# Stage 3 edge aggregation: single-buffered edge inputs, one-hot matrix and sum bank, per-group index tiles, and a one-tile loop

A Trainium2 kernel in raw Bass, reviewed for correctness before it was run.

## The reference

~~~python
import numpy as np
import jax
import jax.numpy as jnp
def _softmax(x, axis=-1):
    return jax.nn.softmax(x, axis=axis)
def _gelu(x):
    return jax.nn.gelu(x, approximate=True)
def _silu(x):
    return jax.nn.silu(x)
def _sigmoid(x):
    return jax.nn.sigmoid(x)
def _layernorm(x, axis=-1, eps=1e-05):
    m = jnp.mean(x, axis=axis, keepdims=True)
    v = jnp.var(x, axis=axis, keepdims=True)
    return (x - m) / jnp.sqrt(v + eps)
def _scatter_add(tgt, idx, src, axis=0):
    return tgt.at[idx].add(src)
def _segment_sum(src, seg, n):
    return jax.ops.segment_sum(src, seg, n)
kernel_name = 'mk_gnn_ffn_d1_gnn_r8_6ed4af'
def setup_inputs(seed: int=0):
    np.random.seed(seed)
    _w = jnp.asarray
    def _rec_inputs():
        import jax
        import jax.numpy as jnp
        _gk = jax.random.key(seed)
        x = -0.0003713 + 1 * jax.random.normal(jax.random.fold_in(_gk, 1), (6250, 256), jnp.float32)
        _s = jax.random.randint(jax.random.fold_in(_gk, 2), (100000,), 0, 6250, jnp.int32)
        _d = jax.random.randint(jax.random.fold_in(_gk, 3), (100000,), 0, 6250, jnp.int32)
        _loop = jnp.arange(6250, dtype=jnp.int32)
        src = jnp.concatenate([_s, _d, _loop])
        dst = jnp.concatenate([_d, _s, _loop])
        _o = jnp.argsort(dst, stable=True)
        src = src[_o]
        dst = dst[_o]
        return (x, src, dst)
    x, src, dst = _rec_inputs()
    def _L0_gnn_setup():
        import jax, jax.numpy as jnp
        import numpy as np
        N = 6250
        E = 50000
        IN_DIM = 256
        H = 8
        D = 32
        LN_EPS = 1e-05
        key = jax.random.key(seed)
        k_x, k_e, k_w, k_a = jax.random.split(key, 4)
        x = jax.random.normal(k_x, (N, IN_DIM), dtype=jnp.float32)
        edge_index = jax.random.randint(k_e, (2, E), 0, N, dtype=jnp.int32)
        w_lim = np.sqrt(6.0 / (IN_DIM + H * D)) * np.sqrt(2.0)
        W = jax.random.uniform(k_w, (IN_DIM, H * D), minval=-w_lim, maxval=w_lim, dtype=jnp.float32)
        a_lim = np.sqrt(6.0 / (2 * D + 1))
        k_as, k_ad = jax.random.split(k_a)
        a_src = jnp.broadcast_to(jax.random.uniform(k_as, (1, D), minval=-a_lim, maxval=a_lim, dtype=jnp.float32), (H, D)).copy()
        a_dst = jnp.broadcast_to(jax.random.uniform(k_ad, (1, D), minval=-a_lim, maxval=a_lim, dtype=jnp.float32), (H, D)).copy()
        gamma = jnp.ones((H * D,), dtype=jnp.float32)
        beta = jnp.zeros((H * D,), dtype=jnp.float32)
        return {'x': x, 'edge_index': edge_index, 'W': W, 'a_src': a_src, 'a_dst': a_dst, 'gamma': gamma, 'beta': beta}
    _L0_gnn_all = _L0_gnn_setup()
    _L0_gnn_in = {k: v for k, v in _L0_gnn_all.items() if k in ('W', 'a_src', 'a_dst', 'gamma', 'beta')}
    del _L0_gnn_all
    def _L0_ffn_setup():
        import jax, jax.numpy as jnp
        import numpy as np
        B, S, H, F, E, K = (8, 512, 256, 512, 16, 2)
        EPS = 1e-05
        key = jax.random.key(seed)
        ks = jax.random.split(key, 9)
        sc = 0.02
        return {'x': jax.random.normal(ks[0], (B, S, H), dtype=jnp.float32), 'gate_w': jax.random.normal(ks[1], (H, E), dtype=jnp.float32) * sc, 'gate_b': jnp.zeros((E,), dtype=jnp.float32), 'w1': jax.random.normal(ks[2], (E, H, F), dtype=jnp.float32) * sc, 'b1': jnp.zeros((E, F), dtype=jnp.float32), 'w2': jax.random.normal(ks[3], (E, F, H), dtype=jnp.float32) * sc, 'b2': jnp.zeros((E, H), dtype=jnp.float32), 'gamma': jnp.ones((H,), dtype=jnp.float32), 'beta': jnp.zeros((H,), dtype=jnp.float32)}
    _L0_ffn_all = _L0_ffn_setup()
    _L0_ffn_in = {k: v for k, v in _L0_ffn_all.items() if k in ('gate_w', 'gate_b', 'w1', 'b1', 'w2', 'b2', 'gamma', 'beta')}
    del _L0_ffn_all
    return {'x': x, 'src': src, 'dst': dst, 'L0_gnn_W': _L0_gnn_in['W'], 'L0_gnn_a_src': _L0_gnn_in['a_src'], 'L0_gnn_a_dst': _L0_gnn_in['a_dst'], 'L0_gnn_gamma': _L0_gnn_in['gamma'], 'L0_gnn_beta': _L0_gnn_in['beta'], 'L0_ffn_gate_w': _L0_ffn_in['gate_w'], 'L0_ffn_gate_b': _L0_ffn_in['gate_b'], 'L0_ffn_w1': _L0_ffn_in['w1'], 'L0_ffn_b1': _L0_ffn_in['b1'], 'L0_ffn_w2': _L0_ffn_in['w2'], 'L0_ffn_b2': _L0_ffn_in['b2'], 'L0_ffn_gamma': _L0_ffn_in['gamma'], 'L0_ffn_beta': _L0_ffn_in['beta']}
def reference(x, src, dst, L0_gnn_W, L0_gnn_a_src, L0_gnn_a_dst, L0_gnn_gamma, L0_gnn_beta, L0_ffn_gate_w, L0_ffn_gate_b, L0_ffn_w1, L0_ffn_b1, L0_ffn_w2, L0_ffn_b2, L0_ffn_gamma, L0_ffn_beta):
    import jax
    import jax.numpy as jnp
    def _L0_gnn_ref(x, edge_index, W, a_src, a_dst, gamma, beta):
        import jax, jax.numpy as jnp
        import numpy as np
        N = 6250
        E = 50000
        IN_DIM = 256
        H = 8
        D = 32
        LN_EPS = 1e-05
        n = x.shape[0]
        src, dst = (edge_index[0], edge_index[1])
        hh = (x @ W).reshape(n, H, D)
        s_src = jnp.einsum('nhd,hd->nh', hh, a_src)
        s_dst = jnp.einsum('nhd,hd->nh', hh, a_dst)
        scores = jax.nn.leaky_relu(s_src[src] + s_dst[dst], negative_slope=0.2)
        m = jax.ops.segment_max(scores, dst, num_segments=n)
        e = jnp.exp(scores - m[dst])
        denom = jax.ops.segment_sum(e, dst, num_segments=n)
        alpha = e / denom[dst]
        msgs = hh[src] * alpha[:, :, None]
        out = jax.ops.segment_sum(msgs, dst, num_segments=n).reshape(n, H * D)
        out = out + x
        mu = jnp.mean(out, axis=-1, keepdims=True)
        var = jnp.mean(jnp.square(out - mu), axis=-1, keepdims=True)
        out = (out - mu) / jnp.sqrt(var + LN_EPS) * gamma + beta
        return jax.nn.elu(out)
    def _L0_ffn_ref(x, gate_w, gate_b, w1, b1, w2, b2, gamma, beta):
        import jax, jax.numpy as jnp
        import numpy as np
        B, S, H, F, E, K = (8, 512, 256, 512, 16, 2)
        EPS = 1e-05
        gate_logits = x @ gate_w + gate_b
        topk_vals, topk_idx = jax.lax.top_k(gate_logits, K)
        topk_w = jax.nn.softmax(topk_vals, axis=-1)
        h = jax.nn.relu(jnp.einsum('bsh,ehf->bsef', x, w1) + b1)
        expert_out = jnp.einsum('bsef,efh->bseh', h, w2) + b2
        sel = jnp.take_along_axis(expert_out, topk_idx[:, :, :, None], axis=2)
        moe = jnp.sum(topk_w[..., None] * sel, axis=2)
        y = x + moe
        mu = jnp.mean(y, axis=-1, keepdims=True)
        var = jnp.var(y, axis=-1, keepdims=True)
        return (y - mu) / jnp.sqrt(var + EPS) * gamma + beta
    edge_index = jnp.stack([src, dst])
    x = x + _L0_gnn_ref(_layernorm(x, axis=-1), edge_index, L0_gnn_W, L0_gnn_a_src, L0_gnn_a_dst, L0_gnn_gamma, L0_gnn_beta)
    x = x + _L0_ffn_ref(_layernorm(x, axis=-1)[None], L0_ffn_gate_w, L0_ffn_gate_b, L0_ffn_w1, L0_ffn_b1, L0_ffn_w2, L0_ffn_b2, L0_ffn_gamma, L0_ffn_beta)[0]
    return x
_drawn_inputs = setup_inputs
def setup_inputs(seed=0):
    import zlib
    import numpy as np
    out = dict(_drawn_inputs(seed))
    spreads = {'L0_gnn_gamma': (1.0, 0.2),
     'L0_gnn_beta': (0.0, 0.1),
     'L0_ffn_gate_b': (0.0, 0.318),
     'L0_ffn_b1': (0.0, 0.8),
     'L0_ffn_b2': (0.0, 0.296),
     'L0_ffn_gamma': (1.0, 0.2),
     'L0_ffn_beta': (0.0, 0.1)}
    factors = {}
    for name, (base, spread) in spreads.items():
        noise = np.random.default_rng([zlib.crc32(name.encode()), seed]).standard_normal(out[name].shape)
        drawn = base * np.exp(spread * noise) if base else spread * noise
        out[name] = jnp.asarray(drawn.astype(out[name].dtype))
    for name, factor in factors.items():
        out[name] = (out[name] * factor).astype(out[name].dtype)
    return out
~~~

## The kernel before

This version passed the check below.

Parts that the change does not touch are left out, as marked.

~~~python
from contextlib import ExitStack
import concourse.bass as bass
import numpy as np
from concourse import mybir
F32 = mybir.dt.float32
BF16 = mybir.dt.bfloat16
I32 = mybir.dt.int32
I16 = mybir.dt.int16
U32 = mybir.dt.uint32
ALU = mybir.AluOpType
ACT = mybir.ActivationFunctionType
AX = mybir.AxisListType
P = 128
N, D = 6250, 256
E = 206250
HEADS, HD = 8, 32
TILES = (N + P - 1) // P
LAST = N - (TILES - 1) * P
FULL = TILES - 1
ROW = D + 2 * HEADS
SUM = D + HEADS
PROJ = D + 2 * HEADS
GRP = 7
NGRP = TILES // GRP
CHUNKS = (E + P - 1) // P
CB = (CHUNKS + P - 1) // P
CFULL = E // P
CREST = E - CFULL * P
EPAD = CB * P * P
NODST = 9999.0
NEVER = 20000.0
WCH = 34
WIN = WCH * P
GROUPS = (9, 9, 8, 8)
GSTART = (0, 9, 18, 26)
GMAX = max(GROUPS)
NG = len(GROUPS)
SPLIT = 3
ROWSTEPS = 8
QUAD = 4
SLOPE = 0.2
IBLK = 1024
SEGS = 2 * TILES + 1
MAXSTEPS = TILES * (CHUNKS + 1) + QUAD
IBLKS = MAXSTEPS // IBLK + 2
EPS = 1e-5
EXPERTS, FF = 16, 512
KD, KF = D // P, FF // P
CAP = (N + P - 1) // P * P + P
PADROWS = EXPERTS * CAP
PADFFN = PADROWS + 2 * P
MAXFFN = 2 * N // P + EXPERTS
FFN_BODY = 4
FFN_LAG = 3
FFN_AHEAD = 3
FFN_SPARE = FFN_LAG + FFN_BODY + FFN_AHEAD
DROWS = PADFFN + FFN_SPARE * P
FFN_LIST = 128
FFN_TILES = MAXFFN + FFN_LAG + FFN_BODY
MINFFN = 2 * N // P
SAFE = 60.0
FAR = 1e30
# ... lines 63 to 78 left out
def build(nc, x, src, dst, W, a_src, a_dst, gamma, beta, gate_w, gate_b, w1, b1, w2, b2, fgamma, fbeta, out, stage=9):
    ctx = ExitStack()
    with ctx:
        def sb(name, shape, dt=F32):
            return ctx.enter_context(nc.sbuf_tensor(name, shape, dt))
        def sem(name):
            return ctx.enter_context(nc.semaphore(name))
        ctx.enter_context(nc.allow_non_contiguous_dma(reason="small constants"))
        table = nc.dram_tensor("table", [TILES * P, ROW], F32).ap()
        schedule = nc.dram_tensor("schedule", [IBLKS * IBLK // ROWSTEPS, 2 * ROWSTEPS], I32).ap()
        src_pad = nc.dram_tensor("src_pad", [EPAD], I32).ap()
        dst_pad = nc.dram_tensor("dst_pad", [EPAD], I32).ap()
        dst_half = nc.dram_tensor("dst_half", [EPAD], I16).ap()
        dispatched = nc.dram_tensor("dispatched", [DROWS, D], F32).ap()
        expert_out = nc.dram_tensor("expert_out", [FFN_TILES * P, D], F32).ap()
# ... lines 94 to 109 left out
        def right(name, shape):
            return weights.enter_context(nc.sbuf_tensor(name, shape, F32, side="right"))
        with ExitStack() as graph:
            def gsb(name, shape, dt=F32):
                return graph.enter_context(nc.sbuf_tensor(name, shape, dt))
            acc = gsb("acc", [P, TILES, SUM])
            with ExitStack() as edge:
                def esb(name, shape, dt=F32):
                    return edge.enter_context(nc.sbuf_tensor(name, shape, dt))
# ... lines 119 to 152 left out
def stage1(nc, x, src, dst, W, a_src, a_dst, table, src_pad, dst_pad, dst_half, x_all, acc, ident, node_iota, node_id,
           neg_first, mean_var, rstd, nmr, norms, dst_tab, src_sc, lo_f, lo_i, chunk_range, unsorted, expert_out,
           zeroed):
    with ExitStack() as ctx:
        def sb(name, shape, dt=F32):
            return ctx.enter_context(nc.sbuf_tensor(name, shape, dt))
        def pb(name, shape, dt=F32):
            return ctx.enter_context(nc.psum_tensor(name, shape, dt))
        def sem(name):
            return ctx.enter_context(nc.semaphore(name))
# ... lines 163 to 229 left out
        def _(sp):
            sp.wait_ge(edges_clear, 1)
            for i, e in enumerate((src, dst)):
                sp.dma_start(edges_i[:, i, 0:CB - 1, :],
                              e[0:(CB - 1) * P * P].rearrange("(b p e) -> p b e", p=P, e=P)).then_inc(edges_in, 16)
                lo = (CB - 1) * P * P
                sp.dma_start(edges_i[0:CFULL % P, i, CB - 1, :],
                              e[lo:CFULL * P].rearrange("(p e) -> p e", e=P)).then_inc(edges_in, 16)
                sp.dma_start(edges_i[CFULL % P:CFULL % P + 1, i, CB - 1, 0:CREST],
                              e[CFULL * P:E].rearrange("(p e) -> p e", p=1)).then_inc(edges_in, 16)
            sp.dma_start(next_i[:, 0:CB - 1, :],
                         dst[1:(CB - 1) * P * P + 1].rearrange("(b p e) -> p b e", p=P, e=P)).then_inc(edges_in, 16)
            lo = (CB - 1) * P * P + 1
            sp.dma_start(next_i[0:CFULL % P, CB - 1, :],
                         dst[lo:CFULL * P + 1].rearrange("(p e) -> p e", e=P)).then_inc(edges_in, 16)
            sp.dma_start(next_i[CFULL % P:CFULL % P + 1, CB - 1, 0:CREST - 1],
                         dst[CFULL * P + 1:E].rearrange("(p e) -> p e", p=1)).then_inc(edges_in, 16)
            sp.wait_ge(x_clear, 1)
            for g in range(NGRP):
                t0 = g * GRP
                nt = GRP if g < NGRP - 1 else GRP - 1
                sp.dma_start(x_all[:, t0:t0 + nt, :],
                             x[t0 * P:(t0 + nt) * P, :].rearrange("(t p) d -> p t d", p=P)).then_inc(x_in[g], 16)
            sp.dma_start(x_all[0:LAST, FULL, :], x[FULL * P:N, :]).then_inc(x_in[NGRP - 1], 16)
            sp.wait_ge(edges_in, 144)
            sp.dma_start(src_pad.rearrange("(b p e) -> p b e", p=P, e=P), edges_i[:, 0, :, :]).then_inc(edges_out, 16)
            sp.dma_start(dst_pad.rearrange("(b p e) -> p b e", p=P, e=P), edges_i[:, 1, :, :]).then_inc(edges_out, 16)
            sp.wait_ge(half_ready, 1)
            sp.dma_start(dst_half.rearrange("(b p e) -> p b e", p=P, e=P), dst_h[:, :, :]).then_inc(edges_out, 16)
            for it in range(1):
                for k in range(GRP):
                    sp.wait_ge(rows_ready, k + 1)
                    sp.dma_start(table[k * P:(k + 1) * P, 0:D], rows[:, k, :]).then_inc(rows_out[k], 16)
            with sp.Fori(1, NGRP) as it:
                for k in range(GRP):
                    sp.wait_ge(rows_ready, it * GRP + (k + 1))
                    sp.dma_start(table[bass.ds(it * (GRP * P) + k * P, P), 0:D], rows[:, k, :]).then_inc(rows_out[k], 16)
            sp.wait_ge(acc_zero, 1)
            sp.dma_start(expert_out[MINFFN * P:FFN_TILES * P, :].rearrange("(t p) d -> p t d", p=P),
# ... lines 269 to 298 left out
        def _(act):
# ... lines 300 to 312 left out
            def norm(k, g, first):
                if not first:
                    act.wait_ge(xn_tr, g - (GRP - 1))
                act.activation(xn[:, k, :], one(x_all[:, bass.ds(g, 1), :]), ACT.Identity,
                               bias=nmr[:, bass.ds(g, 1)], scale=rstd[:, bass.ds(g, 1)]).then_inc(xn_ready, 1)
            def group(g0, first):
                norm(0, g0, first)
                for k in range(GRP):
# ... lines 321 to 330 left out
        def _(dve):
            link = Chain(dve, dve_chain)
            dve.memset(x_all[:, FULL, :], 0.0).then_inc(x_clear, 1)
            dve.memset(edges_i[:, 0, CB - 1, :], 0)
            dve.memset(next_i[:, CB - 1, :], int(NODST))
# ... lines 336 to 338 left out
            for a in range(2):
                for q in range(4):
                    for s in range(2):
                        dve.tensor_copy(a_blk[q * HD:(q + 1) * HD, a, s * HEADS + 4 * a + q:s * HEADS + 4 * a + q + 1],
                                        a_col[q * HD:(q + 1) * HD, s, a:a + 1]).then_inc(a_blk_ready, 1)
            dve.wait_ge(edges_in, 144)
            dve.tensor_copy(dst_h[:, :, :], edges_i[:, 1, :, :]).then_inc(half_ready, 1)
            link(dve.tensor_copy(dst_f[:, :, :], edges_i[:, 1, :, :]))
# ... lines 347 to 405 left out
            def tile(k, g, first):
# ... lines 407 to 411 left out
                dve.tensor_copy(dst_tab[:, bass.ds(g, 1), 0:HEADS].rearrange("p a d -> p (a d)"),
                                ps_h[k % 2][:, SUM:PROJ]).then_inc(rows_ready, 1)
            for k in range(GRP):
                tile(k, k, True)
# ... lines 416 to 419 left out
        def _(pe):
# ... lines 421 to 450 left out
            def project(k, g, first):
# ... lines 452 to 457 left out
                last.then_inc(proj_done, 1)
            def group(g0, first):
                turn(0, g0, first)
                for k in range(GRP):
# ... lines 462 to 471 left out
def stage2(nc, table, schedule, zeroed, src_sc, dst_tab, lo_f, chunk_range, unsorted, neg_first, neg_main, counts,
           seg_max):
    with ExitStack() as ctx:
        def sb(name, shape, dt=F32):
            return ctx.enter_context(nc.sbuf_tensor(name, shape, dt))
        def sem(name):
            return ctx.enter_context(nc.semaphore(name))
        S = SEGS
        B = SEGS + 1
        K = IBLK // P
# ... lines 482 to 517 left out
        def _(pool):
# ... lines 519 to 523 left out
            pool.memset(turn[:, 0:1], 0.0).then_inc(iotas, 1)
            pool.memset(turn[:, TILES:TILES + 1], -float(FULL)).then_inc(iotas, 1)
            pool.memset(turn[:, TILES + 1:TILES + 2], 0.0).then_inc(iotas, 1)
            pool.memset(turn[:, S:B], 0.0).then_inc(iotas, 1)
# ... lines 528 to 609 left out
        def _(sp):
            sp.wait_ge(scores_ready, 1)
            sp.dma_start(table.rearrange("(t p) c -> p t c", p=P)[:, :, D:ROW], scores[:, :, :]).then_inc(scores_out, 16)
            sp.wait_ge(counts_ready, 3)
            blocks = sp.value_load(counts[0:1, 1:2], min_val=1, max_val=IBLKS)
# ... lines 615 to 621 left out
class Steps:
    def __init__(self, nc, ctx, name, schedule, src_pad, dst_pad):
        def sb(what, shape, dt=F32):
            return ctx.enter_context(nc.sbuf_tensor(f"{what}_{name}", shape, dt))
        def sem(what):
            return nc.alloc_semaphore(name=f"{what}_{name}")
# ... lines 628 to 632 left out
    def place(self, q, k):
        return (q & (ROWSTEPS // QUAD - 1)) * QUAD + k
    def tile(self, eng, q, k):
        return eng.value_load(self.row[0:1, bass.ds(self.place(q, k) + ROWSTEPS, 1)], min_val=0, max_val=TILES - 1)
    def fetch(self, sp, q):
# ... lines 638 to 640 left out
        for k in range(QUAD):
            pos = sp.value_load(self.row[0:1, bass.ds(self.place(q, k), 1)], min_val=0, max_val=E)
            for to, of in ((self.src_i, self.src_pad), (self.dst_i, self.dst_pad)):
                sp.dma_start(to[:, k:k + 1], of[bass.ds(pos, P)].rearrange("(p e) -> p e", e=1)).then_inc(self.edges_in, 16)
        sp.wait_ge(self.done, q * QUAD + QUAD)
        sp.sem_inc(self.sp_turn, 1)
def bounds(nc, table, schedule, src_pad, dst_pad, ident, node_iota, neg_first, dst_tab, dst_split, counts, seg_max):
    with ExitStack() as ctx:
        def sb(name, shape, dt=F32):
            return ctx.enter_context(nc.sbuf_tensor(name, shape, dt))
        def pb(name, shape, dt=F32):
            return ctx.enter_context(nc.psum_tensor(name, shape, dt))
        def sem(name):
            return nc.alloc_semaphore(name=name)
# ... lines 655 to 677 left out
        block = ctx.enter_context(nc.Block())
        def step_count(eng):
            return eng.value_load(counts[0:1, 2:3], min_val=0, max_val=MAXSTEPS // QUAD + 1)
        @block.sync
# ... lines 682 to 688 left out
        def _(pool):
            steps = step_count(pool)
            with pool.If(steps > 0):
                with pool.Fori(0, steps) as it:
                    pool.wait_ge(each.edges_in, it * (32 * QUAD) + 32 * QUAD)
                    pool.sem_inc(pool_turn, 1)
                    for k in range(QUAD):
                        pool.indirect_dma_start(gat[:, k, :], None, table,
                                                bass.IndirectOffsetOnAxis(ap=each.src_i[:, k:k + 1], axis=0)).then_inc(landed[k], 16)
        @block.tensor
        def _(pe):
            steps = step_count(pe)
            with pe.If(steps > 0):
                pe.wait_ge(ones_ready, 1)
                with pe.Fori(0, steps) as it:
                    for k in range(QUAD):
                        n = it * QUAD + k + 1
                        pe.wait_ge(hot_ready, n)
                        pe.transpose(ps_hot[:, 0:P], hot[:, :], ident[:, :]).then_inc(hot_tr, 1)
                        pe.wait_ge(diag_ready, n)
                        for q in range(2):
# ... lines 710 to 714 left out
        def _(dve):
# ... lines 716 to 718 left out
            with dve.If(steps > 0):
                def heads(v):
                    return v.unsqueeze(1).to_broadcast([P, HEADS // 2, P])
                def step(it, k):
                    n = it * QUAD + k + 1
                    tile = each.tile(dve, it, k)
                    link(dve.tensor_scalar(rel[:, :], each.dst_i[:, k:k + 1], neg_first[:, bass.ds(tile, 1)], None, ALU.add))
                    dve.tensor_tensor(hot[:, :], node_iota[:, :], rel[:, 0:1].to_broadcast([P, P]),
                                      ALU.is_equal).then_inc(hot_ready, 1)
                    dve.wait_ge(hot_tr, n)
                    link(dve.tensor_scalar(away[:, :], ps_hot[:, 0:P], -1.0, FAR, ALU.add, ALU.mult))
                    dve.wait_ge(landed[k], it * 16 + 16)
                    here = one(seg_max[:, bass.ds(tile, 1), :])
                    dve.tensor_tensor(diag[:, :, :], ident[:, :].unsqueeze(1).to_broadcast([P, HEADS, P]),
# ... lines 733 to 743 left out
                with dve.Fori(0, steps) as it:
                    link.loop(it, 0, 5 * QUAD)
                    dve.wait_ge(each.edges_in, it * (32 * QUAD) + 32 * QUAD)
                    for k in range(QUAD):
                        step(it, k)
# ... lines 749 to 760 left out
def overflow(nc, table, schedule, src_pad, dst_pad, acc, ident, node_iota, neg_first, dst_tab, counts):
    with ExitStack() as ctx:
        def sb(name, shape, dt=F32):
            return ctx.enter_context(nc.sbuf_tensor(name, shape, dt))
        def pb(name, shape, dt=F32):
            return ctx.enter_context(nc.psum_tensor(name, shape, dt))
        def sem(name):
            return nc.alloc_semaphore(name=name)
# ... lines 769 to 791 left out
        block = ctx.enter_context(nc.Block())
        def step_count(eng):
            return eng.value_load(counts[0:1, 0:1], min_val=1, max_val=MAXSTEPS // QUAD + 1)
        @block.sync
# ... lines 796 to 799 left out
        def _(pool):
            with pool.Fori(0, step_count(pool)) as it:
                pool.wait_ge(each.edges_in, it * (32 * QUAD) + 32 * QUAD)
                pool.sem_inc(pool_turn, 1)
                for k in range(QUAD):
                    pool.indirect_dma_start(gat[:, k, :], None, table,
                                            bass.IndirectOffsetOnAxis(ap=each.src_i[:, k:k + 1], axis=0)).then_inc(landed[k], 16)
        @block.scalar
        def _(act):
            act.preload_act_table(ACT.Exp)
            with act.Fori(0, step_count(act)) as it:
                for k in range(QUAD):
                    act.wait_ge(score_ready, it * QUAD + k + 1)
                    act.activation(msg[:, D:SUM], score[:, :], ACT.Exp).then_inc(weight_ready, 1)
        @block.tensor
        def _(pe):
            def step(it, k):
                n = it * QUAD + k + 1
                pe.wait_ge(hot_ready, n)
                tile = each.tile(pe, it, k)
                pe.transpose(ps_hot[:, 0:P], hot[:, :], ident[:, :]).then_inc(hot_tr, 1)
                pe.wait_ge(hotT_ready, n)
                pe.matmul(ps_look[:, 0:2 * HEADS], hotT[:, :], one(dst_tab[:, bass.ds(tile, 1), :]),
                          start=True, stop=True).then_inc(look_done, 1)
                pe.wait_ge(msg_ready, n)
                pe.matmul(ps_sum[:, 0:SUM], hot[:, :], msg[:, :], start=True, stop=True).then_inc(sum_done, 1)
            with pe.Fori(0, step_count(pe)) as it:
                for k in range(QUAD):
                    step(it, k)
        @block.vector
        def _(dve):
            link = Chain(dve, dve_chain)
            def step(it, k):
                n = it * QUAD + k + 1
                tile = each.tile(dve, it, k)
                link(dve.tensor_scalar(rel[:, :], each.dst_i[:, k:k + 1], neg_first[:, bass.ds(tile, 1)], None, ALU.add))
                dve.tensor_tensor(hot[:, :], node_iota[:, :], rel[:, 0:1].to_broadcast([P, P]),
                                  ALU.is_equal).then_inc(hot_ready, 1)
                dve.wait_ge(hot_tr, n)
                dve.tensor_copy(hotT[:, :], ps_hot[:, 0:P]).then_inc(hotT_ready, 1)
                dve.wait_ge(look_done, n)
                dve.wait_ge(landed[k], it * 16 + 16)
                link(dve.tensor_tensor(both[:, :], gat[:, k, D:ROW], ps_look[:, 0:2 * HEADS], ALU.add))
                dve.tensor_tensor(score[:, :], both[:, 0:HEADS], both[:, HEADS:2 * HEADS], ALU.max).then_inc(score_ready, 1)
                dve.wait_ge(weight_ready, n)
                dve.tensor_tensor(msg[:, 0:D].rearrange("p (h d) -> p h d", d=HD),
                                  gat[:, k, 0:D].rearrange("p (h d) -> p h d", d=HD),
                                  msg[:, D:SUM].unsqueeze(2).to_broadcast([P, HEADS, HD]), ALU.mult).then_inc(msg_ready, 1)
                dve.wait_ge(sum_done, n)
                to = one(acc[:, bass.ds(tile, 1), :])
                link(dve.tensor_tensor(to, to, ps_sum[:, 0:SUM], ALU.add))
                dve.sem_inc(each.done, 1)
            with dve.Fori(0, step_count(dve)) as it:
                link.loop(it, 0, 3 * QUAD)
                dve.wait_ge(each.edges_in, it * (32 * QUAD) + 32 * QUAD)
                for k in range(QUAD):
                    step(it, k)
def stage3(nc, table, src_pad, dst_pad, dst_half, acc, node_iota, node_id, neg_main, dst_split, lo_i):
    with ExitStack() as ctx:
        def sb(name, shape, dt=F32):
            return ctx.enter_context(nc.sbuf_tensor(name, shape, dt))
        def pb(name, shape, dt=F32):
            return ctx.enter_context(nc.psum_tensor(name, shape, dt))
        def sem(name):
            return ctx.enter_context(nc.semaphore(name))
        gat = sb("gat", [P, WCH, ROW])
        idx = sb("idx", [P, 2, WCH], I32)
        dst_t = sb("dst_t", [P, 2, WCH], I32)
        rel = sb("rel", [P, 2, WCH])
        dst_row = sb("dst_row", [P, WIN], I16)
        hotT = sb("hotT", [P, 2, WIN], BF16)
        hot = sb("hot", [P, 2, GMAX, P])
        score = sb("score", [P, 2, GMAX, HEADS])
        msg = sb("msg", [P, 2, GMAX, SUM])
        ps_look = [pb(f"ps_look{i}", [P, 512]) for i in range(2)]
        ps_sum = [pb(f"ps_sum{i}", [P, 512]) for i in range(2)]
        iota = pb("ps_iota", [P, P])
        weight = pb("ps_weight", [P, 2, GMAX, HEADS])
        looked = pb("ps_looked", [P, GMAX, 2 * HEADS])
        both = sb("both", [P, GMAX, 2 * HEADS])
        iota_ready = sem("iota_ready")
        denom_ready = sem("denom_ready")
        edges_in = [sem(f"edges_in{i}") for i in range(2)]
        row_in = sem("dst_row_in")
        landed = [sem(f"landed{g}") for g in range(NG)]
        pool_turn = sem("pool_turn")
        sp_turn = sem("sp_turn")
        rel_ready = sem("rel_ready")
        hotT_ready = sem("hotT_ready")
# ... lines 889 to 893 left out
        weight_ready = sem("weight_ready")
        msg_ready = sem("msg_ready")
        sum_done = sem("sum_done")
        added = sem("added")
        block = ctx.enter_context(nc.Block())
        def over_tiles(eng, body):
            body(0, 0, True)
            body(1, 1, True)
            with eng.Fori(1, FULL // 2) as it:
                body(it * 2, 0, False)
                body(it * 2 + 1, 1, False)
            body(FULL, 0, False)
        def uses(t, s):
            return (t - s) * 16 + 32
        @block.sync
        def _(sp):
            def tile(t, s, head):
                if not (head and s == 0) and not (head and s == 1):
                    sp.wait_ge(msg_ready, (t - 1) * NG)
                    sp.sem_inc(sp_turn, 1)
                lo = sp.value_load(lo_i[0:1, bass.ds(t, 1)], min_val=0, max_val=E)
                for to, of in ((idx, src_pad), (dst_t, dst_pad)):
                    sp.dma_start(to[:, s, :], of[bass.ds(lo, WIN)].rearrange("(p e) -> p e", e=WCH)).then_inc(edges_in[s], 16)
                if not (head and s == 0):
                    sp.wait_ge(hotT_ready, t)
                    sp.sem_inc(sp_turn, 1)
                sp.dma_start(dst_row[:, :], dst_half[bass.ds(lo, WIN)].unsqueeze(0).to_broadcast([P, WIN])).then_inc(row_in, 16)
            over_tiles(sp, tile)
        @block.gpsimd
        def _(pool):
            def tile(t, s, head):
                pool.wait_ge(edges_in[s], uses(t, s))
                pool.sem_inc(pool_turn, 1)
                for g in range(NG):
                    if not (head and s == 0):
                        pool.wait_ge(msg_ready, (t - 1) * NG + g + 1)
                        pool.sem_inc(pool_turn, 1)
                    for j in range(GSTART[g], GSTART[g] + GROUPS[g]):
                        pool.indirect_dma_start(gat[:, j, :], None, table,
                                                bass.IndirectOffsetOnAxis(ap=idx[:, s, j:j + 1], axis=0)).then_inc(landed[g], 16)
            over_tiles(pool, tile)
        @block.scalar
        def _(act):
            act.preload_act_table(ACT.Exp)
            def tile(t, s, head):
                for g in range(NG):
                    m, n = g % 2, GROUPS[g]
                    act.wait_ge(score_ready, t * NG + g + 1)
                    if not (head and s == 0 and g < 2):
                        act.wait_ge(sum_done, t * NG + (g - 1))
                    act.activation(weight[:, m, 0:n, :], score[:, m, 0:n, :], ACT.Exp).then_inc(weight_ready, 1)
                    act.activation(msg[:, m, 0:n, D:SUM], score[:, m, 0:n, :], ACT.Exp).then_inc(denom_ready, 1)
            over_tiles(act, tile)
        @block.tensor
        def _(pe):
            def look(t, s, g, head):
                n, m = GROUPS[g], g % 2
                if g == 0:
                    pe.wait_ge(hotT_ready, t + 1)
                if not (head and s == 0 and g < 2):
                    pe.wait_ge(look_read, t * NG + (g - 1))
                by_chunk = hotT[:, s, :].rearrange("n (p j) -> n j p", j=WCH)
                for k in range(n):
                    last = pe.matmul(ps_look[m][:, k * SPLIT * 2 * HEADS:(k + 1) * SPLIT * 2 * HEADS],
                                     by_chunk[:, GSTART[g] + k, :],
                                     dst_split[:, bass.ds(t, 1), :, :].rearrange("p t c h -> p (t c h)"),
                                     start=True, stop=True)
                last.then_inc(look_done, 1)
            def total(t, s, g, head):
                n, m = GROUPS[g], g % 2
                pe.wait_ge(hot_ready, t * NG + g + 1)
                pe.wait_ge(msg_ready, t * NG + g + 1)
                pe.wait_ge(denom_ready, t * NG + g + 1)
                if g == 0 and not head:
                    pe.wait_ge(added, t - 1)
                for k in range(n):
                    last = pe.matmul(ps_sum[s][:, 0:SUM], hot[:, m, k, :], msg[:, m, k, :],
                                     start=(g == 0 and k == 0), stop=(g == NG - 1 and k == n - 1))
                last.then_inc(sum_done, 1)
            def tile(t, s, head, last=False):
                for g in range(NG):
                    if g < NG - 1:
                        look(t, s, g + 1, head)
                    elif not last:
                        look(t + 1, 1 - s, 0, head and s == 0)
                    total(t, s, g, head)
            look(0, 0, 0, True)
            tile(0, 0, True)
            tile(1, 1, True)
            with pe.Fori(1, FULL // 2) as it:
                tile(it * 2, 0, False)
                tile(it * 2 + 1, 1, False)
            tile(FULL, 0, False, last=True)
        @block.vector
        def _(dve):
            def prepare(t, s, head):
                dve.wait_ge(edges_in[s], uses(t, s))
                dve.tensor_scalar(rel[:, s, :], dst_t[:, s, :], neg_main[:, bass.ds(t, 1)], None, ALU.add).then_inc(rel_ready, 1)
                dve.wait_ge(row_in, t * 16 + 16)
                if not head:
                    dve.wait_ge(look_done, (t - 1) * NG)
                dve.tensor_scalar(hotT[:, s, :], dst_row[:, :], node_id[:, bass.ds(t, 1)], None, ALU.is_equal).then_inc(hotT_ready, 1)
            def add(t, s):
                dve.wait_ge(sum_done, (t + 1) * NG)
                to = one(acc[:, bass.ds(t, 1), :])
                dve.tensor_tensor(to, to, ps_sum[s][:, 0:SUM], ALU.add).then_inc(added, 1)
            def group(t, s, g, head):
                n, m, j = GROUPS[g], g % 2, GSTART[g]
                early = head and s == 0 and g < 2
                dve.wait_ge(look_done, t * NG + g + 1)
                dve.tensor_reduce(looked[:, 0:n, :], ps_look[m][:, 0:n * SPLIT * 2 * HEADS].rearrange(
                    "p (j c h) -> p j h c", c=SPLIT, h=2 * HEADS), AX.X, ALU.add).then_inc(look_read, 1)
                dve.wait_ge(landed[g], (t + 1) * (16 * n))
                dve.wait_ge(look_read, t * NG + g + 1)
                dve.tensor_tensor(both[:, 0:n, :], gat[:, j:j + n, D:ROW], looked[:, 0:n, :], ALU.add).then_inc(both_ready, 1)
                dve.wait_ge(both_ready, t * NG + g + 1)
                dve.tensor_reduce(score[:, m, 0:n, :], both[:, 0:n, :].rearrange("p j (c h) -> p j h c", h=HEADS),
                                  AX.X, ALU.max).then_inc(score_ready, 1)
                if not early:
                    dve.wait_ge(sum_done, t * NG + (g - 1))
                if g == 0:
                    dve.wait_ge(rel_ready, t + 1)
                dve.tensor_tensor(hot[:, m, 0:n, :], iota[:, :].unsqueeze(1).to_broadcast([P, n, P]),
                                  rel[:, s, j:j + n].unsqueeze(2).to_broadcast([P, n, P]), ALU.is_equal).then_inc(hot_ready, 1)
                dve.wait_ge(weight_ready, t * NG + g + 1)
                dve.tensor_tensor(msg[:, m, 0:n, 0:D].rearrange("p j (h d) -> p j h d", d=HD),
                                  gat[:, j:j + n, 0:D].rearrange("p j (h d) -> p j h d", d=HD),
                                  weight[:, m, 0:n, :].unsqueeze(3).to_broadcast([P, n, HEADS, HD]),
                                  ALU.mult).then_inc(msg_ready, 1)
            def tile(t, s, head, last=False):
                for g in range(NG):
                    group(t, s, g, head)
                    if g == 0 and not (head and s == 0):
                        add(t - 1, 1 - s)
                    if g == 1 and not last:
                        prepare(t + 1, 1 - s, head and s == 0)
            dve.tensor_copy(iota[:, :], node_iota[:, :]).then_inc(iota_ready, 1)
            prepare(0, 0, True)
            dve.wait_ge(iota_ready, 1)
            tile(0, 0, True)
            tile(1, 1, True)
            with dve.Fori(1, FULL // 2) as it:
                tile(it * 2, 0, False)
                tile(it * 2 + 1, 1, False)
            tile(FULL, 0, False, last=True)
            add(FULL, 0)
def spread_tiles(v, n=GRP):
    return v.unsqueeze(1).to_broadcast([P, n, D])
def group_stats(dve, link, source, stats, mv, spare, mean_var, it):
    dve.memset(spare[:, 1:2], 0.0)
    for k in range(GRP):
        last = dve.bn_stats(stats[:, k, :], source(k))
# ... lines 1046 to 1053 left out
def stage4(nc, gamma, beta, gate_w, gate_b, gw, gb, gate_in, w1, w1_sb, w1_in, x_all, acc, mean_var, rstd, nmr, norms):
    with ExitStack() as ctx:
        def sb(name, shape, dt=F32):
            return ctx.enter_context(nc.sbuf_tensor(name, shape, dt))
        def sem(name):
            return ctx.enter_context(nc.semaphore(name))
# ... lines 1060 to 1083 left out
        def tile(k, it):
            return bass.ds(it * GRP + k, 1)
        def group(it):
            return bass.ds(it * GRP, GRP)
        @block.sync
        def _(sp):
# ... lines 1090 to 1093 left out
            for q in range(4):
                e = slice(EXPERTS // 4 * q, EXPERTS // 4 * (q + 1))
                sp.dma_start(w1_sb[:, e, :, :].rearrange("p e a f -> p (e a) f"),
                             w1[e, :, :].rearrange("e (a p) f -> p (e a) f", p=P)).then_inc(w1_in, 16)
        def over_passes(eng, one_pass, link=None, links=0):
            for g in range(3):
                one_pass(g, g % 2, True, g >= 1, g >= 2)
# ... lines 1101 to 1185 left out
def route(nc, gw, gb, gate_in, w2, w2_sb, w2_in, dispatched, x_all, ident, rstd, nmr, slots, gates, taken):
    with ExitStack() as ctx:
        def sb(name, shape, dt=F32):
            return ctx.enter_context(nc.sbuf_tensor(name, shape, dt))
        def pb(name, shape, dt=F32):
            return ctx.enter_context(nc.psum_tensor(name, shape, dt))
        def sem(name):
            return ctx.enter_context(nc.semaphore(name))
# ... lines 1194 to 1236 left out
        SENT = 16 * 2 * GRP
        block = ctx.enter_context(nc.Block())
        def tile(k, g):
            return bass.ds(g * GRP + k, 1)
        def group(g):
            return bass.ds(g * GRP, GRP)
        def over_groups(eng, body):
            body(0, 0, None)
            body(1, 1, None)
# ... lines 1246 to 1339 left out
        def _(dve):
# ... lines 1341 to 1346 left out
            def router(it, s, n):
# ... lines 1348 to 1362 left out
                link(dve.tensor_tensor(both[:, :, :], pick[:, 0, :, :], pick[:, 1, :, :], ALU.add))
                dve.tensor_tensor(both_h[:, :, :], both[:, :, :], per_tile(valid[:, group(it)]), ALU.mult).then_inc(both_ready, 1)
                dve.wait_ge(ediff_ready, it + 1)
                link(dve.tensor_scalar(rsum[:, :], ediff[:, :], 1.0, None, ALU.add))
# ... lines 1367 to 1387 left out
            ROUTER_LINKS = 22
# ... lines 1389 to 1402 left out
def stage5(nc, dispatched, taken, slots, rows_l, expert_l, passes_i):
    with ExitStack() as ctx:
        def sb(name, shape, dt=F32):
            return ctx.enter_context(nc.sbuf_tensor(name, shape, dt))
        def sem(name):
            return ctx.enter_context(nc.semaphore(name))
        X1 = EXPERTS + 1
        L = FFN_LIST
# ... lines 1411 to 1485 left out
def stage6(nc, b1, b2, w1_sb, w2_sb, w1_in, w2_in, dispatched, expert_out, ident, rows_l, expert_l, passes_i):
    with ExitStack() as ctx:
        def sb(name, shape, dt=F32):
            return ctx.enter_context(nc.sbuf_tensor(name, shape, dt))
        def pb(name, shape, dt=F32):
            return ctx.enter_context(nc.psum_tensor(name, shape, dt))
        def sem(name):
            return ctx.enter_context(nc.semaphore(name))
        B = FFN_BODY
# ... lines 1495 to 1519 left out
        MAXPASS = (MAXFFN + FFN_LAG + B - 1) // B
        def pass_count(eng):
            return eng.value_load(passes_i[0:1, 0:1], min_val=3, max_val=MAXPASS)
        def expert(eng, i, back):
            return eng.value_load(expert_l[0:1, bass.ds(i + (4 - back), 1)], min_val=0, max_val=EXPERTS - 1)
        def row(eng, i):
            return eng.value_load(rows_l[0:1, bass.ds(i, 1)], min_val=0, max_val=DROWS - P)
        @block.sync
# ... lines 1528 to 1655 left out
def stage7(nc, fgamma, fbeta, expert_out, out, x_all, rstd, nmr, slots, gates):
    with ExitStack() as ctx:
        def sb(name, shape, dt=F32):
            return ctx.enter_context(nc.sbuf_tensor(name, shape, dt))
        def sem(name):
            return ctx.enter_context(nc.semaphore(name))
# ... lines 1662 to 1691 left out
        def tile(k, it):
            return bass.ds(it * GRP + k, 1)
        def group(it):
            return bass.ds(it * GRP, GRP)
        PASS_LINKS = 9
        def over_groups(eng, body):
            body(0, 0)
            with eng.Fori(0, (NGRP - 3) // 2) as it:
                body(it * 2 + 1, 1)
                body(it * 2 + 2, 0)
        def over_passes(eng, one_pass, link=None):
            one_pass(0, 0, None)
            with eng.Fori(0, (NGRP - 3) // 2) as it:
# ... lines 1705 to 1713 left out
        def _(pool):
            def fetch(g, s, last=False):
                pool.wait_ge(slots_staged, g + 1)
                pool.sem_inc(pool_turn, 1)
# ... lines 1718 to 1813 left out
_INS = ["x", "src", "dst", "L0_gnn_W", "L0_gnn_a_src", "L0_gnn_a_dst", "L0_gnn_gamma", "L0_gnn_beta", "L0_ffn_gate_w",
        "L0_ffn_gate_b", "L0_ffn_w1", "L0_ffn_b1", "L0_ffn_w2", "L0_ffn_b2", "L0_ffn_gamma", "L0_ffn_beta"]
def kernel(**inputs):
# ... lines 1817 to 1820 left out
    for name in _INS:
        a = np.ascontiguousarray(inputs[name])
        arrays[f"in_{name}_dram"] = a
        args.append(nc.dram_tensor(f"in_{name}_dram", a.shape, mybir.dt.from_np(a.dtype), kind="ExternalInput").ap())
    args.append(nc.dram_tensor("out_0_dram", (N, D), F32, kind="ExternalOutput").ap())
# ... lines 1826 to 1829 left out
~~~

## The change

The main message-passing stage drops its two-way buffering of `idx`, `dst_t`, `rel`, `hotT` and `ps_sum`, saving SBUF and one PSUM bank. Source indices now live in four per-group tiles with their own semaphores, so a group's next indices can be fetched as soon as that group's gathers have landed. Preparation is split into `columns` (the relative destination) and `rows` (the transposed one-hot), each placed where its single buffer has just become free. All five engines then share one loop that runs tile 0, tiles 1 to 47, and tile 48.

~~~diff
--- before.py
+++ after.py
@@ -862,25 +862,26 @@
             return ctx.enter_context(nc.psum_tensor(name, shape, dt))
         def sem(name):
             return ctx.enter_context(nc.semaphore(name))
         gat = sb("gat", [P, WCH, ROW])
-        idx = sb("idx", [P, 2, WCH], I32)
-        dst_t = sb("dst_t", [P, 2, WCH], I32)
-        rel = sb("rel", [P, 2, WCH])
+        idx = [sb(f"idx{g}", [P, GROUPS[g]], I32) for g in range(NG)]
+        dst_t = sb("dst_t", [P, WCH], I32)
+        rel = sb("rel", [P, WCH])
         dst_row = sb("dst_row", [P, WIN], I16)
-        hotT = sb("hotT", [P, 2, WIN], BF16)
+        hotT = sb("hotT", [P, WIN], BF16)
         hot = sb("hot", [P, 2, GMAX, P])
         score = sb("score", [P, 2, GMAX, HEADS])
+        both = sb("both", [P, GMAX, 2 * HEADS])
         msg = sb("msg", [P, 2, GMAX, SUM])
         ps_look = [pb(f"ps_look{i}", [P, 512]) for i in range(2)]
-        ps_sum = [pb(f"ps_sum{i}", [P, 512]) for i in range(2)]
+        ps_sum = pb("ps_sum", [P, 512])
         iota = pb("ps_iota", [P, P])
         weight = pb("ps_weight", [P, 2, GMAX, HEADS])
         looked = pb("ps_looked", [P, GMAX, 2 * HEADS])
-        both = sb("both", [P, GMAX, 2 * HEADS])
         iota_ready = sem("iota_ready")
         denom_ready = sem("denom_ready")
-        edges_in = [sem(f"edges_in{i}") for i in range(2)]
+        idx_in = [sem(f"idx_in{g}") for g in range(NG)]
+        dst_in = sem("dst_in")
         row_in = sem("dst_row_in")
         landed = [sem(f"landed{g}") for g in range(NG)]
         pool_turn = sem("pool_turn")
         sp_turn = sem("sp_turn")
@@ -896,111 +897,111 @@
         sum_done = sem("sum_done")
         added = sem("added")
         block = ctx.enter_context(nc.Block())
         def over_tiles(eng, body):
-            body(0, 0, True)
-            body(1, 1, True)
-            with eng.Fori(1, FULL // 2) as it:
-                body(it * 2, 0, False)
-                body(it * 2 + 1, 1, False)
-            body(FULL, 0, False)
-        def uses(t, s):
-            return (t - s) * 16 + 32
+            body(0, True)
+            with eng.Fori(1, FULL) as it:
+                body(it, False)
+            body(FULL, False, True)
         @block.sync
         def _(sp):
-            def tile(t, s, head):
-                if not (head and s == 0) and not (head and s == 1):
-                    sp.wait_ge(msg_ready, (t - 1) * NG)
-                    sp.sem_inc(sp_turn, 1)
+            def of_group(v, lo, g):
+                return v[bass.ds(lo, WIN)].rearrange("(p e) -> p e", e=WCH)[:, GSTART[g]:GSTART[g] + GROUPS[g]]
+            def tile(t, head, last=False):
                 lo = sp.value_load(lo_i[0:1, bass.ds(t, 1)], min_val=0, max_val=E)
-                for to, of in ((idx, src_pad), (dst_t, dst_pad)):
-                    sp.dma_start(to[:, s, :], of[bass.ds(lo, WIN)].rearrange("(p e) -> p e", e=WCH)).then_inc(edges_in[s], 16)
-                if not (head and s == 0):
+                if not head:
                     sp.wait_ge(hotT_ready, t)
                     sp.sem_inc(sp_turn, 1)
                 sp.dma_start(dst_row[:, :], dst_half[bass.ds(lo, WIN)].unsqueeze(0).to_broadcast([P, WIN])).then_inc(row_in, 16)
+                for g in range(NG):
+                    if not head:
+                        sp.wait_ge(landed[g], t * (16 * GROUPS[g]))
+                        sp.sem_inc(sp_turn, 1)
+                    sp.dma_start(idx[g][:, :], of_group(src_pad, lo, g)).then_inc(idx_in[g], 16)
+                if not head:
+                    sp.wait_ge(rel_ready, t)
+                    sp.sem_inc(sp_turn, 1)
+                sp.dma_start(dst_t[:, :], dst_pad[bass.ds(lo, WIN)].rearrange("(p e) -> p e", e=WCH)).then_inc(dst_in, 16)
             over_tiles(sp, tile)
         @block.gpsimd
         def _(pool):
-            def tile(t, s, head):
-                pool.wait_ge(edges_in[s], uses(t, s))
-                pool.sem_inc(pool_turn, 1)
+            def tile(t, head, last=False):
                 for g in range(NG):
-                    if not (head and s == 0):
+                    pool.wait_ge(idx_in[g], t * 16 + 16)
+                    pool.sem_inc(pool_turn, 1)
+                    if not head:
                         pool.wait_ge(msg_ready, (t - 1) * NG + g + 1)
                         pool.sem_inc(pool_turn, 1)
-                    for j in range(GSTART[g], GSTART[g] + GROUPS[g]):
-                        pool.indirect_dma_start(gat[:, j, :], None, table,
-                                                bass.IndirectOffsetOnAxis(ap=idx[:, s, j:j + 1], axis=0)).then_inc(landed[g], 16)
+                    for k in range(GROUPS[g]):
+                        pool.indirect_dma_start(gat[:, GSTART[g] + k, :], None, table,
+                                                bass.IndirectOffsetOnAxis(ap=idx[g][:, k:k + 1], axis=0)).then_inc(landed[g], 16)
             over_tiles(pool, tile)
         @block.scalar
         def _(act):
             act.preload_act_table(ACT.Exp)
-            def tile(t, s, head):
+            def tile(t, head, last=False):
                 for g in range(NG):
                     m, n = g % 2, GROUPS[g]
                     act.wait_ge(score_ready, t * NG + g + 1)
-                    if not (head and s == 0 and g < 2):
+                    if not (head and g < 2):
                         act.wait_ge(sum_done, t * NG + (g - 1))
                     act.activation(weight[:, m, 0:n, :], score[:, m, 0:n, :], ACT.Exp).then_inc(weight_ready, 1)
                     act.activation(msg[:, m, 0:n, D:SUM], score[:, m, 0:n, :], ACT.Exp).then_inc(denom_ready, 1)
             over_tiles(act, tile)
         @block.tensor
         def _(pe):
-            def look(t, s, g, head):
+            by_chunk = hotT[:, :].rearrange("n (p j) -> n j p", j=WCH)
+            def look(t, g, head):
                 n, m = GROUPS[g], g % 2
                 if g == 0:
                     pe.wait_ge(hotT_ready, t + 1)
-                if not (head and s == 0 and g < 2):
+                if not (head and g < 2):
                     pe.wait_ge(look_read, t * NG + (g - 1))
-                by_chunk = hotT[:, s, :].rearrange("n (p j) -> n j p", j=WCH)
                 for k in range(n):
                     last = pe.matmul(ps_look[m][:, k * SPLIT * 2 * HEADS:(k + 1) * SPLIT * 2 * HEADS],
                                      by_chunk[:, GSTART[g] + k, :],
                                      dst_split[:, bass.ds(t, 1), :, :].rearrange("p t c h -> p (t c h)"),
                                      start=True, stop=True)
                 last.then_inc(look_done, 1)
-            def total(t, s, g, head):
+            def total(t, g, head):
                 n, m = GROUPS[g], g % 2
                 pe.wait_ge(hot_ready, t * NG + g + 1)
                 pe.wait_ge(msg_ready, t * NG + g + 1)
                 pe.wait_ge(denom_ready, t * NG + g + 1)
                 if g == 0 and not head:
-                    pe.wait_ge(added, t - 1)
+                    pe.wait_ge(added, t)
                 for k in range(n):
-                    last = pe.matmul(ps_sum[s][:, 0:SUM], hot[:, m, k, :], msg[:, m, k, :],
+                    last = pe.matmul(ps_sum[:, 0:SUM], hot[:, m, k, :], msg[:, m, k, :],
                                      start=(g == 0 and k == 0), stop=(g == NG - 1 and k == n - 1))
                 last.then_inc(sum_done, 1)
-            def tile(t, s, head, last=False):
+            def tile(t, head, last=False):
                 for g in range(NG):
                     if g < NG - 1:
-                        look(t, s, g + 1, head)
+                        look(t, g + 1, head)
                     elif not last:
-                        look(t + 1, 1 - s, 0, head and s == 0)
-                    total(t, s, g, head)
-            look(0, 0, 0, True)
-            tile(0, 0, True)
-            tile(1, 1, True)
-            with pe.Fori(1, FULL // 2) as it:
-                tile(it * 2, 0, False)
-                tile(it * 2 + 1, 1, False)
-            tile(FULL, 0, False, last=True)
+                        look(t + 1, 0, False)
+                    total(t, g, head)
+            look(0, 0, True)
+            over_tiles(pe, tile)
         @block.vector
         def _(dve):
-            def prepare(t, s, head):
-                dve.wait_ge(edges_in[s], uses(t, s))
-                dve.tensor_scalar(rel[:, s, :], dst_t[:, s, :], neg_main[:, bass.ds(t, 1)], None, ALU.add).then_inc(rel_ready, 1)
+            def columns(t, head):
+                dve.wait_ge(dst_in, t * 16 + 16)
+                if not head:
+                    dve.wait_ge(hot_ready, t * NG)
+                dve.tensor_scalar(rel[:, :], dst_t[:, :], neg_main[:, bass.ds(t, 1)], None, ALU.add).then_inc(rel_ready, 1)
+            def rows(t, head):
                 dve.wait_ge(row_in, t * 16 + 16)
                 if not head:
-                    dve.wait_ge(look_done, (t - 1) * NG)
-                dve.tensor_scalar(hotT[:, s, :], dst_row[:, :], node_id[:, bass.ds(t, 1)], None, ALU.is_equal).then_inc(hotT_ready, 1)
-            def add(t, s):
-                dve.wait_ge(sum_done, (t + 1) * NG)
+                    dve.wait_ge(look_done, t * NG)
+                dve.tensor_scalar(hotT[:, :], dst_row[:, :], node_id[:, bass.ds(t, 1)], None, ALU.is_equal).then_inc(hotT_ready, 1)
+            def add(t):
+                dve.wait_ge(sum_done, t * NG + NG)
                 to = one(acc[:, bass.ds(t, 1), :])
-                dve.tensor_tensor(to, to, ps_sum[s][:, 0:SUM], ALU.add).then_inc(added, 1)
-            def group(t, s, g, head):
+                dve.tensor_tensor(to, to, ps_sum[:, 0:SUM], ALU.add).then_inc(added, 1)
+            def group(t, g, head):
                 n, m, j = GROUPS[g], g % 2, GSTART[g]
-                early = head and s == 0 and g < 2
+                early = head and g < 2
                 dve.wait_ge(look_done, t * NG + g + 1)
                 dve.tensor_reduce(looked[:, 0:n, :], ps_look[m][:, 0:n * SPLIT * 2 * HEADS].rearrange(
                     "p (j c h) -> p j h c", c=SPLIT, h=2 * HEADS), AX.X, ALU.add).then_inc(look_read, 1)
                 dve.wait_ge(landed[g], (t + 1) * (16 * n))
@@ -1013,31 +1014,27 @@
                     dve.wait_ge(sum_done, t * NG + (g - 1))
                 if g == 0:
                     dve.wait_ge(rel_ready, t + 1)
                 dve.tensor_tensor(hot[:, m, 0:n, :], iota[:, :].unsqueeze(1).to_broadcast([P, n, P]),
-                                  rel[:, s, j:j + n].unsqueeze(2).to_broadcast([P, n, P]), ALU.is_equal).then_inc(hot_ready, 1)
+                                  rel[:, j:j + n].unsqueeze(2).to_broadcast([P, n, P]), ALU.is_equal).then_inc(hot_ready, 1)
                 dve.wait_ge(weight_ready, t * NG + g + 1)
                 dve.tensor_tensor(msg[:, m, 0:n, 0:D].rearrange("p j (h d) -> p j h d", d=HD),
                                   gat[:, j:j + n, 0:D].rearrange("p j (h d) -> p j h d", d=HD),
                                   weight[:, m, 0:n, :].unsqueeze(3).to_broadcast([P, n, HEADS, HD]),
                                   ALU.mult).then_inc(msg_ready, 1)
-            def tile(t, s, head, last=False):
+            def tile(t, head, last=False):
+                columns(t, head)
+                if not head:
+                    add(t - 1)
                 for g in range(NG):
-                    group(t, s, g, head)
-                    if g == 0 and not (head and s == 0):
-                        add(t - 1, 1 - s)
-                    if g == 1 and not last:
-                        prepare(t + 1, 1 - s, head and s == 0)
+                    if g == NG - 1 and not last:
+                        rows(t + 1, False)
+                    group(t, g, head)
             dve.tensor_copy(iota[:, :], node_iota[:, :]).then_inc(iota_ready, 1)
-            prepare(0, 0, True)
+            rows(0, True)
             dve.wait_ge(iota_ready, 1)
-            tile(0, 0, True)
-            tile(1, 1, True)
-            with dve.Fori(1, FULL // 2) as it:
-                tile(it * 2, 0, False)
-                tile(it * 2 + 1, 1, False)
-            tile(FULL, 0, False, last=True)
-            add(FULL, 0)
+            over_tiles(dve, tile)
+            add(FULL)
 def spread_tiles(v, n=GRP):
     return v.unsqueeze(1).to_broadcast([P, n, D])
 def group_stats(dve, link, source, stats, mv, spare, mean_var, it):
     dve.memset(spare[:, 1:2], 0.0)
~~~

## The check

The check is the build for the chip, then a run in the instruction-level simulator with its race detector on. The run must end, and the outputs must be finite and agree with the reference within bounds. The ways it can end:

A. it passes
B. a data race: two accesses to the same memory (SBUF, PSUM or DRAM) that nothing orders, a PSUM bank conflict among them
C. a semaphore race: a wait that different increments can meet, or an increment or clear that is not ordered with a wait and can change what the wait sees
D. deadlock or hang: instructions wait on each other for ever, whether the build finds the cycle, the simulator stops, or the run times out
E. NaN or inf turns up in an output or on the way
F. wrong values: finite, but they differ from the reference by more than the check allows
G. a read of memory that was never written or still holds another tile's data, or an access out of bounds
H. the build refuses the kernel: no space, an operand or instruction that the hardware rules do not allow, or a check of the builder such as low-precision accumulation
I. the chip stops the program with an error

## The review, before the run

The greatest risk is reuse of buffers that are no longer doubled. Next come the wait counts after the loop change, then a cycle between SP, Pool, PE and DVE. `TILES` is 49 and `FULL` is 48. `over_tiles` therefore runs 0, then `Fori(1, FULL)` = 1..47, then 48, so each tile runs once.

**`hotT` (DVE writes, PE reads).**
- `rows(t)` waits `look_done >= t*NG`, which means all four lookups of tile t-1 are complete.
- It sits before group 3 of tile t-1. At that point `look(t-1,3)` needs only `total(t-1,1)` and two `look_read` increments of that tile. Groups 0 to 2 have already supplied them.
- PE's `look(t,0)` then waits `hotT_ready >= t+1`, and DVE issued `rows(t)` before group 3. `total(t-1,3)` follows it. No cycle.

**`ps_sum` (PE writes, DVE reads).**
- `add(t-1)` waits `sum_done >= t*NG` and runs before group 0 of tile t.
- `total(t,0)` waits `added >= t`, which is exactly the adds of tiles 0..t-1.
- Lookups running meanwhile use the other banks, `ps_look`. The final `add(FULL)` waits for 196, and 49*4 = 196.

**`rel` and `dst_t`.**
- `columns(t)` waits `dst_in >= 16t+16` and `hot_ready >= t*NG`, so every reader of the old `rel` has finished.
- SP refills `dst_t` only after `rel_ready >= t`, which is `columns(t-1)`.

**`dst_row`.** SP waits `hotT_ready >= t`, so `rows(t-1)` has consumed it. `rows(t)` waits `row_in >= 16t+16`.

**`idx[g]`.**
- SP waits `landed[g] >= t*16*GROUPS[g]`: 144 per tile for g 0 and 1, 128 for g 2 and 3. This is the full total of every gather so far.
- Tile t's gathers cannot add to it early, because Pool waits `idx_in[g] >= 16t+16` from the very DMA that SP issues next. No partial DMA count can satisfy the wait.

**`gat`.** Pool waits `msg_ready >= (t-1)*NG+g+1` before overwriting group g. DVE's `landed` wait is again the exact total.

**`score`, `weight`, `msg`, `hot`, `looked`, `both`.** These keep their old ordering.
- A `score` half is rewritten only after `look(g+2)`, which PE issues after `total(g)` has waited on `denom_ready`.
- The `sum_done` waits of ACT and DVE use `t*NG+(g-1)`. At t=1, g=0 that is 3, so `total(0,2)` has released half 0.

**Deadlock through SP's order.**
- SP tile t needs `rows(t-1)`, then `landed` of t-1, then `columns(t-1)`. All of these come before DVE first needs `dst_in` for tile t.
- Gathers of t-1 depend only on messages of t-2 and on the index DMAs of SP's tile t-1.
- `rows(t)` needs only the first DMA of SP's tile t.
- At the head, SP tile 0 waits for nothing, and `rows(1)` needs `hotT_ready >= 1` and `look_done >= 4`. Both are reachable.

**Last tile.** `last=True` suppresses `rows(49)` on DVE and `look(49,0)` on PE. No index reaches 49.

**Indexing.**
- `of_group` slices columns `GSTART[g]:GSTART[g]+GROUPS[g]` of the same `(p e)` view. Column k of `idx[g]` is therefore old column `GSTART[g]+k`, matching `gat[:, GSTART[g] + k, :]`.
- The greatest address is below E + 4352 = 210602, inside `EPAD` = 212992.
- `by_chunk` is unchanged apart from the dropped slot.

**Space.** `hotT` halves and one PSUM bank goes away. `iota`, `weight` and `looked` keep their relative order, each starting a whole bank earlier. Three more semaphores are needed than before.

**Numerics.** The per-tile accumulation order into `ps_sum` and `acc` is the same, and each `acc` tile is still added once.

**Least trusted place.** The SP block carries the most doubt. It slices a view that already has a register offset, and it has six dynamic DMAs behind waits taken straight from the loop variable. Dynamic views are already rearranged elsewhere in this file, and the counts close exactly, so the remaining doubt lies in the builder and not in the ordering.

Chances: A 88%, B 4%, C 2%, D 2%, E 0.5%, F 1%, G 0.5%, H 1.5%, I 0.5%.

Forecast: A.

## The result

The version passed the check. It also gave the right result on a Trainium2 chip.

## Why

The version ended, and its values matched the reference in the simulator and on a Trainium2 chip. No run with a part left out is shown, so every slip below is worked out from the code and was not run. The base version passed the check, so what needed a new argument was each place where two slots became one.

**`hotT`.** PE reads it and DVE rewrites it once per tile. Past tile 0, `rows(t)` runs `dve.wait_ge(look_done, t * NG)` before the rewrite, which counts all four lookups of every tile up to t-1. The old bound `(t - 1) * NG` suited two slots. If it had been kept, `rows(t)` could have rewritten the single slot while the fourth lookup of tile t-1 was still reading it, because group 2 guarantees only three of them.

**The place of `rows`.** In PE's code, `look(t + 1, 0, False)` stands before the last `total` of tile t, and it waits for `hotT_ready`. DVE calls `rows(t + 1, False)` before group 3 of tile t, so that wait is met. In DVE's code `add(t)` comes later, in the next tile, and waits for that last `total`. Had `rows(t + 1, ...)` stood after `add(t)`, DVE would have waited for `sum_done` from a `total` that stands behind PE's lookup, while the lookup waited for `hotT_ready` from DVE.

`rows` cannot move far forward either. The fourth lookup of a tile stands behind `total` of group 1, which needs DVE's group 1. A call before group 1 would therefore have closed a cycle too.

**`ps_sum`.** One bank now serves every tile. `pe.wait_ge(added, t)` requires the adds of tiles 0..t-1, and `add(t - 1)` stands before group 0 of tile t. The old value `t - 1` was right for two banks. Kept, it would no longer by itself have held `total(t, 0)` back until DVE had read tile t-1. The order would then have rested on `add(t - 1)` standing ahead of group 0 in DVE's queue, since `total(t, 0)` also waits for that group's `hot_ready` and `msg_ready`.

**`rel` and `dst_t`.** `dve.wait_ge(hot_ready, t * NG)` protects the old `rel` from being overwritten early. `dve.wait_ge(rel_ready, t + 1)` in group 0 orders the new write before its read on the same engine. SP refills `dst_t` only after `sp.wait_ge(rel_ready, t)`.

**`idx[g]`.** SP waits for `landed[g]` at `t * (16 * GROUPS[g])`, the whole total of the gathers issued so far. Gathers of tile t wait for `idx_in[g]` from the DMA that SP issues after that wait. No early increment can stand in for a missing one, although several DMAs share the semaphore. A target one tile lower would have let SP overwrite indices that gathers in flight still need.

**`score`.** It keeps two halves. Group g+2 starts after its lookup, which PE issues after `total` of group g has waited for `denom_ready`. Both activations that read the half have finished by then.

**Counts.** `over_tiles` runs tile 0, tiles 1..47 and tile 48. The final `add(FULL)` waits for 196, which is 49 tiles of four groups.

The evidence does not settle where the PSUM allocator put `iota`, `weight` and `looked`, since its rules are not shown. It does not show whether any margin was narrow in time, nor whether the change made the kernel faster.

## On a chip

The Trainium PSUM page says that two engines on one bank and quadrant at once raise an error, often with wrong data. The check counts a PSUM bank conflict among the races that it looks for. The chip run gave the right result, but one right run does not cover every interleaving; for `ps_sum`, the ordering rests on the `added` and `sum_done` waits in the code.

## The review in hindsight

The forecast was right. The step that decided it was taking each buffer that lost a slot and checking that its reuse wait now covers the tile just before, as in "`total(t,0)` waits `added >= t`, which is exactly the adds of tiles 0..t-1", together with the place of `rows` before group 3.

Two statements were weaker than they sound. "`iota`, `weight` and `looked` keep their relative order, each starting a whole bank earlier" assumes how the allocator places tensors. The listing shows the order and shapes of the `pb` calls, not where the tensors land.

The `rel` paragraph closed the overwrite but left out the other half. A write and a later read on the Vector engine can need a wait between them, and `dve.wait_ge(rel_ready, t + 1)` supplies it. The code was sound there; the review did not name the line.

## What to carry to other kernels

When a double buffer becomes single, recompute every reuse wait: a bound that allowed one tile of slack, such as `t - 1`, usually has to become `t`. Then check in code order that the refill stands before anything on that engine that waits for work queued behind the refill's consumer. When several DMAs share a semaphore, wait for the full total and make sure the next DMAs cannot start before that total has landed, since the DMA page warns that later completions can fill a partial count.
